# A change to a kernel

A Trainium2 kernel in raw Bass. Each change is traced through the code before it is run; then its result is given, and at the end why.

## The inputs

From the reference program:

~~~python
kernel_name = 'mk_gnn_resnorm_d2_gnn_r8_b1e5bc'
~~~

The reference program's inputs, by name, type and shape:

~~~text
x: float32 [6250, 128]
src: int32 [106250]
dst: int32 [106250]
edge_attr_64: float32 [106250, 64]
edge_weight: float32 [106250]
L0_gnn_w1: float32 [128, 128]
L0_gnn_w2: float32 [128, 128]
L0_gnn_a: float32 [1, 128]
L1_gnn_We1: float32 [64, 128]
L1_gnn_be1: float32 [128]
L1_gnn_We2: float32 [128, 128]
L1_gnn_be2: float32 [128]
L1_gnn_Wt: float32 [1, 128]
L1_gnn_bt: float32 [128]
L1_gnn_Wn1: float32 [256, 128]
L1_gnn_bn1: float32 [128]
L1_gnn_Wn2: float32 [128, 128]
L1_gnn_bn2: float32 [128]
~~~

## The kernel

This version passes the check below. Parts that the changes do not touch are left out, as marked.

~~~python
from contextlib import ExitStack
import concourse.bass as bass
from concourse import mybir
ALU = mybir.AluOpType
ACT = mybir.ActivationFunctionType
F32 = mybir.dt.float32
BF16 = mybir.dt.bfloat16
I32 = mybir.dt.int32
P = 128
C = 128
NODES = 6250
EDGES = 106250
HEADS = 8
HC = C // HEADS
DC = HEADS + 1
EC = 64
NB = -(-NODES // P)
NCH = 7
NC = NB // NCH
QE = 512
NQ = -(-EDGES // QE)
QP = NQ // 2
TAIL = EDGES - (NQ - 1) * QE
GQ, GT = 3, 12
NG = -(-NQ // GQ)
RG = 4
LASTQ = NQ - (NG - 1) * GQ
W = 64
NP = 6400
HALO = 2
BT = GT + 2 * HALO
LT_TILES = (NG - 1) * GT + BT
NO_NODE = 30000
BIG = float(2 ** 100)
EPS = 1e-5
RB = 4
assert NCH * NC == NB and 2 * QP == NQ and NQ % RB == 0
def is_int(v):
    return isinstance(v, int)
def need(eng, sem, value):
    if is_int(value) and value <= 0:
        return
    eng.wait_ge(sem, value)
def build(nc, x, src, dst, attr, ew, w1, w2, a, We1, be1, We2, be2, Wt, bt, Wn1, bn1, Wn2, bn2,
          hi_d, y_d, rel_d, scan_d, out):
    with ExitStack() as ctx:
        def sb(name, shape, dt=F32):
            return ctx.enter_context(nc.sbuf_tensor(name, shape, dt))
        def sem(name):
            return ctx.enter_context(nc.semaphore(name))
        T = sb("T", [P, 2 * NB, 3, C], BF16)
        acc = sb("acc", [P, 2, NP])
        L = sb("L", [P, RG, BT * HEADS])
        G = sb("G", [P, RG, GT * C])
        Dbc = sb("Dbc", [P, RG, GT * P], BF16)
        ohT = sb("ohT", [P, GQ, QE], BF16)
        oh = sb("oh", [P, GT * W])
        msg = sb("msg", [P, GT * C])
        V = sb("V", [P, GQ, QE])
        E = sb("E", [P, GQ, QE])
        Dsc = sb("Dsc", [BT, RG, P + 1])
        X16 = sb("X16", [BT, P])
        link = sb("link", [P, P + 1])
# ... lines 64 to 67 left out
        XM = sb("XM", [P, P])
        EXT = sb("EXT", [P, P])
        EXs = sb("EXs", [P, GT, DC])
        R64 = sb("R64", [P, NQ * 4])
        IDX = sb("IDX", [P, NQ * 4], I32)
        idx = sb("idx", [P, RG, GT], I32)
        baseR = sb("baseR", [1, NQ], I32)
        tabR = sb("tabR", [1, NQ], I32)
# ... lines 76 to 88 left out
        wN2 = sb("wN2", [P, C])
        bn1B = sb("bn1B", [P, C])
        bn2R = sb("bn2R", [1, C])
        st = sb("st", [P, NCH, 6])
        mv = sb("mv", [P, 2, NCH, 2])
        ve = sb("ve", [P, 2, NCH])
        sd = sb("sd", [P, 2, NCH])
        rs = sb("rs", [P, 2, NCH])
        nm = sb("nm", [P, 2, NCH])
        rd = sb("rd", [P, NCH, HEADS])
        TF = T[:, :, :, :].rearrange("p b k c -> p (b k c)").bitcast(F32)
        xN = TF[:, 0:NB * C].rearrange("p (b c) -> p b c", b=NB)
        xT = acc[:, 0, :]
        oh2 = acc[:, 1, 0:2 * QE]
        hjr = acc[:, 1, 2 * QE:2 * QE + 4 * 2 * C].rearrange("p (r b c) -> p r b c", r=4, b=2)
        D4i = G[0:QP, 0, 0:2 * QE].bitcast(I32).rearrange("p (k e) -> p k e", k=2)
        S4i = G[0:QP, 1, 0:2 * QE].bitcast(I32).rearrange("p (k e) -> p k e", k=2)
        D4 = G[0:QP, 2, 0:2 * QE].rearrange("p (k e) -> p k e", k=2)
        S4 = msg[0:QP, 0:2 * QE].rearrange("p (k e) -> p k e", k=2)
        DR = V[0:QP, 0:2, :]
        DS = oh2[0:QP, 0:2 * QE].rearrange("p (k e) -> p k e", k=2)
        P4i = E[0:QP, 0:2, :].bitcast(I32)
        D128 = Dbc[0:QP, 0, 0:2 * QE].rearrange("p (k e) -> p k e", k=2)
        B64i = sb("B64i", [QP, 2], I32)
        B64 = sb("B64", [QP, 2])
        front = oh[0:HALO, 0:P]
        back = oh[0:16, P:2 * P]
        hiS = G[:, 3, 0:8 * C].rearrange("p (r b c) -> p r b c", r=4, b=2)
        X1 = TF[:, 0:NB * C].rearrange("p (b c) -> p b c", b=NB)
        T2 = TF[:, NB * C:3 * NB * C]
        CW = NCH * C
        def chunk_buffers(at):
            return [T2[:, (at + i) * CW:(at + i + 1) * CW].rearrange("p (b c) -> p b c", b=NCH) for i in range(2)]
        xc = chunk_buffers(0)
        xs = chunk_buffers(2)
        yS = chunk_buffers(4)
        x1T = T2[:, 6 * CW:7 * CW]
        T3 = T2[:, 7 * CW:2 * NB * C]
        Yb = T3[:, 0:RB * QE].rearrange("p (r c) -> p r c", r=RB)
        ewB = T3[:, RB * QE:2 * RB * QE].rearrange("p (r c) -> p r c", r=RB)
        atB = T3[:, 2 * RB * QE:2 * RB * QE + RB * 4 * EC].rearrange("p (r c) -> p r c", r=RB)
        atS = msg[0:EC, 0:QE]
        r1S = msg[:, QE:2 * QE]
        twS = G[:, 0, 0:QE]
        efS = G[:, 0, QE:2 * QE]
        zS = G[:, 1, 0:QE]
        hS = G[:, 1, QE:2 * QE]
        ohB = G[:, 2, 0:4 * W]
        accH = acc[:, 0, :]
        accD = acc[0:DC, 1, :]
        ps = [ctx.enter_context(nc.psum_tensor(f"ps{i}", [P, 512], F32)) for i in range(8)]
        s_w = sem("weights_loaded")
        s_col = sem("columns_loaded")
        s_x = sem("x_loaded")
        s_fill = sem("fills_done")
        s_e = sem("edge_lists_loaded")
        s_row = sem("base_row_loaded")
        s_own = sem("vector_steps")
        s_tab = sem("block_columns_made")
        s_c = sem("constants_made")
        s_c2 = sem("constants_step")
        s_p = sem("prologue_vector_steps")
        s_xt = sem("x_transposed")
        s_xtc = sem("x_transposed_copied")
        s_hh = sem("projections_ready")
        s_hic = sem("hi_copied")
        s_h1 = sem("hj_first_parts")
        s_hr = sem("hj_remainders")
        s_h2 = sem("hj_second_parts")
        s_h3 = sem("hj_third_parts")
        s_odd = sem("odd_blocks_copied")
        s_hw = [sem(f"hi_written_{i}") for i in range(4)]
        s_et = sem("edge_lists_transposed")
        s_etc = sem("edge_lists_copied")
        s_sw = sem("scan_lists_written")
        s_zero = sem("accumulators_cleared")
        s_idx = sem("indices_staged")
        s_g = [sem(f"rows_gathered_{i}") for i in range(RG)]
        s_db = [sem(f"block_destinations_loaded_{i}") for i in range(RG)]
        s_ds = [sem(f"scan_destinations_loaded_{i}") for i in range(RG)]
        s_ohT = sem("block_onehots_ready")
        s_u = sem("sums_ready")
        s_v = sem("scaled_sums_ready")
        s_lk = sem("leaky_ready")
        s_log = sem("logits_ready")
        s_lc = sem("logits_copied")
        s_lt = sem("logits_transposed")
        s_lx = sem("links_spread")
        s_mask = sem("links_ready")
        s_r1 = sem("first_scan_done")
        s_sh1 = sem("carry_down_ready")
        s_r2 = sem("second_scan_done")
        s_r3 = sem("third_scan_done")
        s_sh2 = sem("carry_up_ready")
        s_r4 = sem("fourth_scan_done")
        s_xm = sem("max_subtracted")
        s_exp = sem("exponentials_ready")
        s_ext = sem("exponentials_transposed")
        s_exs = sem("exponentials_copied")
        s_oh = sem("window_onehots_ready")
        s_msg = sem("messages_ready")
        s_agg = sem("aggregates_ready")
        s_acc = sem("aggregates_added")
        s_m = {n: sem("mid_" + n) for n in ("gT", "dmax", "rd", "gat", "xs", "st", "mv", "ve", "sd", "rs", "nm",
                                            "x1", "xT", "xTc", "y", "ys", "cl")}
        s_mx = [sem(f"mid_x_loaded_{i}") for i in range(2)]
        s_yw = [sem(f"y_written_{i}") for i in range(2)]
        s_gy = [sem(f"y_gathered_{i}") for i in range(RB)]
        s_at = [sem(f"attributes_loaded_{i}") for i in range(RB)]
        s_ew = [sem(f"edge_weights_loaded_{i}") for i in range(RB)]
        s_b = {n: sem("edge_" + n) for n in ("at", "atc", "h1", "r1", "ef", "tw", "efs", "z", "zs", "h", "oh",
                                             "agg", "acc", "idx", "cl")}
        s_f = {n: sem("last_" + n) for n in ("o", "xs", "st", "mv", "ve", "sd", "rs", "nm", "x1")}
        s_out = [sem(f"output_written_{i}") for i in range(2)]
        s_passed = {n: sem("waits_passed_" + n) for n in ("sp", "pool", "pe")}
        ctx.enter_context(nc.allow_non_contiguous_dma(reason="a few hundred words in all"))
        block = ctx.enter_context(nc.Block())
        def pair_of(pair, part, blocks):
            flat = T[:, :, :, :].rearrange("p b k c -> p b (k c)")
            if is_int(pair):
                return flat[:, 4 * pair:4 * pair + 2 * blocks:2, part * C:(part + 1) * C]
            return flat[:, bass.ds(4 * pair, blocks, 2), part * C:(part + 1) * C]
        def passed(eng, name):
            eng.sem_inc(s_passed[name], 1)
        def quads(g):
            return LASTQ if is_int(g) and g == NG - 1 else GQ
        def run_steps(eng, step):
            for g in range(RG):
                step(g, g % RG, g // RG)
            turns = (NG - 1 - RG) // RG - 1
            with eng.Fori(0, turns) as k:
                for i in range(RG):
                    step(RG * k + RG + i, i, k + 1)
            for g in range(RG + RG * turns, NG + 2):
                step(g, g % RG, g // RG)
        def stage(g, lag):
            if is_int(g):
                return g - lag if 0 <= g - lag < NG else None
            return g - lag
        def later(q, lag):
            if is_int(q):
                return q - lag if 0 <= q - lag < NQ else None
            return q - lag
        def slot(r, k, lag):
            d = r - lag
            return d % RB, k + d // RB
        def run_edges(eng, edge):
            for q in range(2 * RB):
                edge(q, q % RB, q // RB)
            with eng.Fori(2, NQ // RB - 1) as k:
                for r in range(RB):
                    edge(k * RB + r, r, k)
            for q in range(NQ - RB, NQ + 4):
                edge(q, q % RB, q // RB)
        @block.sync
        def _(sp):
            sp.dma_start(W12[:, 0:C], w1).then_inc(s_w, 16)
            sp.dma_start(W12[:, C:2 * C], w2).then_inc(s_w, 16)
            FB = NB - 1
# ... lines 248 to 286 left out
            with sp.Fori(0, NB // 8) as k:
                for r in range(4):
                    sp.wait_ge(s_hic, 4 * k + r + 1)
                    sp.dma_start(hi_d[bass.ds((k * 8 + r * 2) * P, 2 * P), :].rearrange("(b p) c -> p b c", p=P),
                                 hiS[:, r, :, :]).then_inc(s_hw[r], 16)
            sp.wait_ge(s_hic, NB // 2 + 1)
# ... lines 293 to 297 left out
            def step(g, s, n):
                f = stage(g, 0)
                if f is not None:
                    need(sp, s_ohT, GQ * (f - RG + 1))
                    cnt = quads(f) * QE
                    sp.dma_start(Dbc[:, s, 0:cnt],
                                 rel_d[bass.ds(f * (GQ * QE), cnt)].rearrange("(o e) -> o e", o=1)
                                 .to_broadcast([P, cnt])).then_inc(s_db[s], 16)
                    need(sp, s_lx, f - RG + 1)
                    passed(sp, "sp")
                    sp.dma_start(Dsc[:, s, :], bass.AP(scan_d.tensor, f * (GT * P), [[P, BT], [1, P + 1]])
                                 ).then_inc(s_ds[s], 16)
            run_steps(sp, step)
            sp.wait_ge(s_acc, 2 * NQ)
            def load_x(c):
                if c >= NC:
                    return
                need(sp, s_m["xs"], c - 1)
                b1 = min((c + 1) * NCH, FB)
                if b1 < (c + 1) * NCH:
                    sp.dma_start(xc[c % 2][0:NODES - FB * P, NCH - 1, :], x[FB * P:NODES, :]).then_inc(s_mx[c % 2], 16)
                sp.dma_start(xc[c % 2][:, 0:b1 - c * NCH, :],
                             x[c * CW:b1 * P, :].rearrange("(b p) c -> p b c", p=P)).then_inc(s_mx[c % 2], 16)
            load_x(0)
            load_x(1)
            for c in range(NC):
                sp.wait_ge(s_m["ys"], c + 1)
                sp.dma_start(y_d[c * CW:(c + 1) * CW, :].rearrange("(b p) c -> p b c", p=P),
                             yS[c % 2]).then_inc(s_yw[c % 2], 16)
                load_x(c + 2)
            def load(q, r, last=False):
                need(sp, s_b["at"], q - RB + 1)
                need(sp, s_b["tw"], q - RB + 1)
                if not last:
                    sp.dma_start(atB[:, r, :].rearrange("p (t c) -> p t c", c=EC),
                                 attr[bass.ds(q * QE, QE), :].rearrange("(t p) c -> p t c", p=P)).then_inc(s_at[r], 16)
                    sp.dma_start(ewB[:, r, :], ew[bass.ds(q * QE, QE)].rearrange("(o e) -> o e", o=1)
                                 .to_broadcast([P, QE])).then_inc(s_ew[r], 16)
                    return
                full = TAIL // P
                e0 = q * QE
                sp.wait_ge(s_b["cl"], 1)
                sp.dma_start(atB[:, r, 0:full * EC].rearrange("p (t c) -> p t c", c=EC),
                             attr[e0:e0 + full * P, :].rearrange("(t p) c -> p t c", p=P)).then_inc(s_at[r], 16)
                sp.dma_start(atB[0:TAIL - full * P, r, full * EC:(full + 1) * EC],
                             attr[e0 + full * P:EDGES, :]).then_inc(s_at[r], 16)
                sp.dma_start(ewB[:, r, 0:TAIL], ew[e0:EDGES].rearrange("(o e) -> o e", o=1)
                             .to_broadcast([P, TAIL])).then_inc(s_ew[r], 16)
            for q in range(RB):
                load(q, q)
            with sp.Fori(0, NQ // RB - 2) as k:
                for r in range(RB):
                    load(k * RB + RB + r, r)
            for q in range(NQ - RB, NQ):
                load(q, q % RB, q == NQ - 1)
            for c in range(NC):
                sp.wait_ge(s_f["x1"], c + 1)
                b1 = min((c + 1) * NCH, FB)
                sp.dma_start(out[c * CW:b1 * P, :].rearrange("(b p) c -> p b c", p=P),
                             yS[c % 2][:, 0:b1 - c * NCH, :]).then_inc(s_out[c % 2], 16)
            last = yS[(NC - 1) % 2]
            sp.dma_start(out[FB * P:NODES, :], last[0:NODES - FB * P, NCH - 1, :]).then_inc(s_out[(NC - 1) % 2], 16)
            sp.wait_ge(s_out[0], 16 * ((NC + 1) // 2 + NC % 2))
            sp.wait_ge(s_out[1], 16 * (NC // 2 + 1 - NC % 2))
        @block.gpsimd
        def _(pool):
            pool.memset(ident[:, :], 0.0).then_inc(s_c2, 1)
            pool.memset(down[:, :], 0.0).then_inc(s_c2, 1)
            pool.memset(up[:, :], 0.0).then_inc(s_c2, 1)
            pool.memset(Aw[:, :], 1.0).then_inc(s_c2, 1)
            pool.memset(X16[:, :], 1.0).then_inc(s_c2, 1)
            pool.iota(iotaI[:, :], [[1, W]], base=0, channel_multiplier=0).then_inc(s_c2, 1)
            pool.iota(pI[:, :], [[1, 1]], base=0, channel_multiplier=1).then_inc(s_c2, 1)
            pool.wait_ge(s_c2, 7)
            for m, off in ((ident, 0), (down, HEADS), (up, -HEADS)):
                pool.affine_select(out=m[:, :], in_=m[:, :], compare_op=ALU.not_equal, fill=1.0, base=off,
                                   pattern=[[-1, P]], channel_multiplier=1).then_inc(s_c, 1)
            pool.affine_select(out=Aw[:, :], in_=Aw[:, :], compare_op=ALU.is_ge, fill=0.0, base=0,
                               pattern=[[-HC, HEADS]], channel_multiplier=1).then_inc(s_c2, 1)
            pool.affine_select(out=X16[:, :], in_=X16[:, :], compare_op=ALU.is_ge, fill=0.0, base=0,
                               pattern=[[1, P]], channel_multiplier=-HEADS).then_inc(s_c2, 1)
            pool.wait_ge(s_c2, 9)
            pool.affine_select(out=X16[:, :], in_=X16[:, :], compare_op=ALU.is_ge, fill=0.0, base=HEADS - 1,
                               pattern=[[-1, P]], channel_multiplier=HEADS).then_inc(s_c, 1)
            pool.affine_select(out=Aw[:, :], in_=Aw[:, :], compare_op=ALU.is_ge, fill=0.0, base=HC - 1,
                               pattern=[[HC, HEADS]], channel_multiplier=-1).then_inc(s_c, 1)
            for i in range(4):
                pool.wait_ge(s_hw[i], 16 * (NB // 8 + (i == 0)))
            pool.wait_ge(s_etc, 16)
            pool.wait_ge(s_sw, 16 * 6)
            def step(g, s, n):
                f = stage(g, 0)
                if f is None:
                    return
                pool.wait_ge(s_idx, f + 1)
                need(pool, s_msg, f - RG + 1)
                passed(pool, "pool")
                for t in range(quads(f) * 4):
                    pool.indirect_dma_start(
                        out=G[:, s, t * C:(t + 1) * C], out_offset=None, in_=hi_d[:, :],
                        in_offset=bass.IndirectOffsetOnAxis(ap=idx[:, s, t:t + 1], axis=0)).then_inc(s_g[s], 16)
            run_steps(pool, step)
            pool.wait_ge(s_yw[0], 16 * ((NC + 1) // 2))
            pool.wait_ge(s_yw[1], 16 * (NC // 2))
            def gather_y(q, r):
                pool.wait_ge(s_b["idx"], q + 1)
                need(pool, s_b["zs"], q - RB + 1)
                passed(pool, "pool")
                for t in range(4):
                    pool.indirect_dma_start(
                        out=Yb[:, r, t * C:(t + 1) * C], out_offset=None, in_=y_d[:, :],
                        in_offset=bass.IndirectOffsetOnAxis(ap=idx[:, r, t:t + 1], axis=0)).then_inc(s_gy[r], 16)
            for q in range(RB):
                gather_y(q, q)
            with pool.Fori(0, NQ // RB - 1) as k:
                for r in range(RB):
                    gather_y(k * RB + RB + r, r)
        U = ps[0:3]
        Lp, LTp, EXp, AG = ps[3], ps[4], ps[5], ps[6:8]
        shp = EXp[:, P:P + 2]
        @block.scalar
        def _(act):
            for c in range(NC):
                act.wait_ge(s_xt, c + 1)
                for i, w_ in ((0, 4), (1, 3)):
                    act.activation(xT[:, c * CW + i * 512:c * CW + i * 512 + w_ * P], ps[i][:, 0:w_ * P],
                                   ACT.Copy).then_inc(s_xtc, 1)
            def second_part(pair, r, blocks=2):
                act.wait_ge(s_hr, pair + 1)
                act.activation(pair_of(pair, 1, blocks), hjr[:, r, 0:blocks, :], ACT.Copy).then_inc(s_h2, 1)
            def first_parts(pair, r, k, blocks=2):
                act.wait_ge(s_hh, pair + 1)
                need(act, s_hw[r], 16 * k)
                src_ = ps[2 + r][:, 0:blocks * 2 * C].rearrange("p (b h c) -> p b h c", b=blocks, h=2)
                act.activation(hiS[:, r, 0:blocks, :], src_[:, :, 0, :], ACT.Copy).then_inc(s_hic, 1)
                act.activation(pair_of(pair, 0, blocks), src_[:, :, 1, :], ACT.Copy).then_inc(s_h1, 1)
            for r in range(4):
                first_parts(r, r, 0)
                if r:
                    second_part(r - 1, r - 1)
            with act.Fori(1, NB // 8) as k:
                for r in range(4):
                    first_parts(4 * k + r, r, k)
                    second_part(4 * k + r - 1, (r - 1) % 4)
            first_parts(NB // 2, 0, NB // 8, 1)
            second_part(NB // 2 - 1, 3)
            second_part(NB // 2, 0, 1)
            def stage_idx(f, s):
                cnt = quads(f) * 4
                act.activation(idx[:, s, 0:cnt], IDX[:, bass.ds(f * GT, cnt)], ACT.Copy).then_inc(s_idx, 1)
            act.wait_ge(s_etc, 16)
            for f in range(RG):
                stage_idx(f, f)
            def step(g, s, n):
                f, b, p = stage(g, 0), stage(g, 1), stage(g, 2)
                nq = quads(f) if f is not None else 0
                def scaled(j):
                    if j >= nq:
                        return
                    act.wait_ge(s_u, f * GQ + j + 1)
                    need(act, s_lk, (f - 1) * GQ + j + 1)
                    act.activation(V[:, j, :], U[j][:, :], ACT.Copy, scale=0.3).then_inc(s_v, 1)
                def keep(of, at, j):
                    if of is None or j >= quads(of):
                        return
                    act.wait_ge(s_log, of * GQ + j + 1)
                    logit = Lp[:, j * 32:(j + 1) * 32]
                    half = HALO * HEADS
                    if j == 0 and (not is_int(of) or of):
                        act.activation(L[:, (at - 1) % RG, BT * HEADS - half:BT * HEADS], logit[:, 0:half], ACT.Copy)
                    if j == GQ - 1:
                        act.activation(L[:, (at + 1) % RG, 0:half], logit[:, half:2 * half], ACT.Copy)
                    act.activation(L[:, at, half + j * 32:half + (j + 1) * 32], logit, ACT.Copy).then_inc(s_lc, 1)
                scaled(0)
                if f is not None and (not is_int(f) or f + RG < NG):
                    stage_idx(f + RG, s)
                if p is not None:
                    act.wait_ge(s_ext, p + 1)
                    need(act, s_agg, GQ * p)
                    act.activation(EXs[:, :, 1:DC],
                                   EXp[:, HALO * HEADS:(HALO + GT) * HEADS].rearrange("p (t h) -> p t h", h=HEADS),
                                   ACT.Copy).then_inc(s_exs, 1)
                if b is not None:
                    act.wait_ge(s_lx, b + 1)
                    need(act, s_r4, b)
                    act.activation(link[:, :], LTp[:, P:2 * P + 1], ACT.Copy, scale=BIG).then_inc(s_mask, 1)
                keep(b, (s - 1) % RG, 2)
                scaled(1)
                keep(f, s, 0)
                scaled(2)
                keep(f, s, 1)
                if b is not None:
                    act.wait_ge(s_xm, b + 1)
                    need(act, s_ext, b)
                    act.activation(EXT[:, :], XM[:, :], ACT.Exp).then_inc(s_exp, 1)
            run_steps(act, step)
            def scale_rows(c, S, src_x, dst_x):
                act.wait_ge(S["nm"], c + 1)
                for i in range(NCH):
                    ins = act.activation(dst_x[:, i, :], src_x[:, i, :], ACT.Identity,
                                         bias=nm[:, c % 2, i:i + 1], scale=rs[:, c % 2, i:i + 1])
                ins.then_inc(S["x1"], 1)
            def deviation(c, S):
                act.wait_ge(S["ve"], c + 1)
                act.activation(sd[:, c % 2, :], ve[:, c % 2, :], ACT.Sqrt).then_inc(S["sd"], 1)
            for c in range(NC + 1):
                if c < NC:
                    deviation(c, s_m)
                if c >= 1:
                    act.wait_ge(s_m["xT"], c)
                    need(act, s_m["y"], c - 1)
                    act.activation(x1T[:, 0:512], ps[2][:, :], ACT.Copy).then_inc(s_m["xTc"], 1)
                    act.activation(x1T[:, 512:CW], ps[3][:, 0:CW - 512], ACT.Copy).then_inc(s_m["xTc"], 1)
                if c < NC:
                    scale_rows(c, s_m, xs[c % 2], X1[:, c * NCH:(c + 1) * NCH, :])
            def stage_b(q, r):
                act.activation(idx[:, r, 0:4], IDX[:, bass.ds(q * 4, 4)], ACT.Copy).then_inc(s_b["idx"], 1)
            for q in range(RB):
                stage_b(q, q)
            def edge(q, r, k):
                z, e, h = later(q, 3), later(q, 2), later(q, 1)
                if z is not None:
                    act.wait_ge(s_b["zs"], z + 1)
                    need(act, s_b["agg"], z)
                    act.activation(hS, zS, ACT.Relu).then_inc(s_b["h"], 1)
                    if not is_int(z) or z + RB < NQ:
                        stage_b(z + RB, (r - 3) % RB)
                if e is not None:
                    rr, kk = slot(r, k, 2)
                    act.wait_ge(s_ew[rr], 16 * (kk + 1))
                    need(act, s_b["efs"], e)
                    act.activation(twS, ewB[:, rr, :], ACT.Sigmoid, bias=cols[:, 4:5],
                                   scale=cols[:, 3:4]).then_inc(s_b["tw"], 1)
                if h is not None:
                    act.wait_ge(s_b["h1"], h + 1)
                    need(act, s_b["ef"], h)
                    act.activation(r1S, ps[1][:, :], ACT.Relu, bias=cols[:, 1:2]).then_inc(s_b["r1"], 1)
            run_edges(act, edge)
            for c in range(NC):
                deviation(c, s_f)
                need(act, s_out[c % 2], 16 * (c // 2))
                scale_rows(c, s_f, xs[c % 2], yS[c % 2])
        @block.vector
        def _(dve):
            steps = [0]
            def settled(ins):
                steps[0] += 1
                ins.then_inc(s_own, 1)
                dve.wait_ge(s_own, steps[0])
            dve.memset(xN[:, NB - 1, :], 0.0).then_inc(s_fill, 1)
            settled(dve.memset(P4i[:, :, :], NO_NODE))
            dve.memset(D4i[:, 1, :], NO_NODE).then_inc(s_fill, 1)
            dve.memset(S4i[:, 1, :], 0).then_inc(s_fill, 1)
            dve.memset(P4i[0:1, 0, 0:1], -1).then_inc(s_fill, 1)
            dve.memset(T[W:P, 2 * NB - 1, :, :], 0.0).then_inc(s_fill, 1)
            dve.memset(front, -1.0).then_inc(s_fill, 1)
            dve.memset(back, -1.0).then_inc(s_fill, 1)
            dve.memset(xT[:, NB * C:NP], 0.0).then_inc(s_fill, 1)
            dve.memset(L[:, :, :], 0.0).then_inc(s_fill, 1)
            dve.memset(EXs[:, :, 0:1], 1.0).then_inc(s_fill, 1)
            dve.wait_ge(s_c, 5)
            dve.wait_ge(s_c2, 7)
            dve.tensor_copy(iotaF[:, :], iotaI[:, :])
            dve.tensor_copy(pF[:, :], pI[:, :])
            dve.wait_ge(s_col, 16 * 11)
            dve.tensor_scalar(Aw[:, :], Aw[:, :], cols[:, 0:1], None, ALU.mult)
            dve.wait_ge(s_row, 16)
            settled(dve.tensor_scalar(tabR[:, :], baseR[:, :], -W, None, ALU.bitwise_and))
# ... lines 566 to 580 left out
            def remainder(pair, r, blocks=2):
                dve.wait_ge(s_h1, pair + 1)
                hj = ps[2 + r][:, 0:blocks * 2 * C].rearrange("p (b h c) -> p b h c", b=blocks, h=2)[:, :, 1, :]
                dve.tensor_tensor(hjr[:, r, 0:blocks, :], hj, pair_of(pair, 0, blocks),
                                  ALU.subtract).then_inc(s_hr, 1)
            def third_part(pair, r, blocks=2):
                dve.wait_ge(s_h2, pair + 1)
                dve.tensor_tensor(pair_of(pair, 2, blocks), hjr[:, r, 0:blocks, :], pair_of(pair, 1, blocks),
                                  ALU.subtract).then_inc(s_h3, 1)
# ... lines 590 to 604 left out
            def block_onehot(f, s, n, j):
                if j == 0:
                    dve.wait_ge(s_db[s], 16 * (n + 1))
                need(dve, s_u, (f - 1) * GQ + j + 1)
                dve.tensor_scalar(ohT[:, j, :], Dbc[:, s, j * QE:(j + 1) * QE], pF[:, 0:1], None,
                                  ALU.is_equal).then_inc(s_ohT, 1)
            for j in range(GQ):
                block_onehot(0, 0, 0, j)
            def step(g, s, n):
                f, b, p, nx = stage(g, 0), stage(g, 1), stage(g, 2), stage(g, -1)
                nq = quads(f) if f is not None else 0
                nxq = quads(nx) if nx is not None else 0
                def leaky(j):
                    if j >= nq:
                        return
                    dve.wait_ge(s_v, f * GQ + j + 1)
                    need(dve, s_log, (f - 1) * GQ + j + 1)
                    dve.tensor_tensor(E[:, j, :], U[j][:, :], V[:, j, :], ALU.max).then_inc(s_lk, 1)
                def add(j):
                    if p is None or j >= quads(p):
                        return
                    dve.wait_ge(s_agg, p * GQ + j + 1)
                    need(dve, s_acc, 2 * (p * GQ + j))
                    base = dve.value_load(baseR[0:1, bass.ds(p * GQ + j, 1)], min_val=0, max_val=NODES - 1)
                    w_ = acc[:, 0, bass.ds(base, W)]
                    dve.tensor_tensor(w_, AG[j % 2][:, 0:W], w_, ALU.add).then_inc(s_acc, 1)
                    w_ = accD[:, bass.ds(base, W)]
                    dve.tensor_tensor(w_, AG[j % 2][0:DC, W:2 * W], w_, ALU.add).then_inc(s_acc, 1)
                def nxt(j):
                    if j < nxq:
                        block_onehot(nx, (s + 1) % RG, n + (s + 1) // RG, j)
                leaky(0)
                nxt(0)
                if p is not None:
                    dve.wait_ge(s_exs, p + 1)
                    need(dve, s_agg, GQ * p)
                    cnt = quads(p) * 4
                    ex = EXp[:, HALO * HEADS:(HALO + cnt) * HEADS]
                    dve.tensor_tensor(msg[:, 0:cnt * C].rearrange("p (a c) -> p a c", c=HC),
                                      ex.unsqueeze(2).to_broadcast([P, cnt * HEADS, HC]),
                                      G[:, (s - 2) % RG, 0:cnt * C].rearrange("p (a c) -> p a c", c=HC),
                                      ALU.mult).then_inc(s_msg, 1)
                leaky(1)
# ... lines 648 to 672 left out
                if b is not None:
                    need(dve, s_agg, GQ * b)
                    cnt = quads(b) * 4
                    dve.tensor_tensor(oh[:, 0:cnt * W].rearrange("p (t n) -> p t n", n=W),
                                      iotaF[:, :].unsqueeze(1).to_broadcast([P, cnt, W]),
                                      R64[:, bass.ds(b * GT, cnt)].unsqueeze(2).to_broadcast([P, cnt, W]),
                                      ALU.is_equal).then_inc(s_oh, 1)
            run_steps(dve, step)
            def moments(c, S):
                dve.wait_ge(S["xs"], c + 1)
                for i in range(NCH):
                    ins = dve.bn_stats(st[:, i, :], xs[c % 2][:, i, :])
                ins.then_inc(S["st"], 1)
                dve.wait_ge(S["st"], c + 1)
                need(dve, S["x1"], c - 1)
                for i in range(NCH):
                    ins = dve.bn_aggr(mv[:, c % 2, i, :], st[:, i, :])
                ins.then_inc(S["mv"], 1)
                dve.wait_ge(S["mv"], c + 1)
                dve.tensor_scalar(ve[:, c % 2, :], mv[:, c % 2, :, 1], EPS, None, ALU.add).then_inc(S["ve"], 1)
            def factors(c, S):
                dve.wait_ge(S["sd"], c + 1)
                dve.reciprocal(rs[:, c % 2, :], sd[:, c % 2, :]).then_inc(S["rs"], 1)
                dve.wait_ge(S["rs"], c + 1)
                dve.scalar_tensor_tensor(out=nm[:, c % 2, :], in0=mv[:, c % 2, :, 0], scalar=-1.0,
                                         in1=rs[:, c % 2, :], op0=ALU.mult, op1=ALU.mult).then_inc(S["nm"], 1)
            BANKS = ((0, 4), (4, NCH - 4))
# ... lines 700 to 733 left out
            def edge(q, r, k):
                g4, z, e = later(q, 4), later(q, 3), later(q, 2)
                t = later(q, 0)
                if g4 is not None:
                    dve.wait_ge(s_b["agg"], g4 + 1)
                    need(dve, s_b["acc"], g4)
                    base = dve.value_load(baseR[0:1, bass.ds(g4, 1)], min_val=0, max_val=NODES - 1)
                    w_ = accH[:, bass.ds(base, W)]
                    dve.tensor_tensor(w_, ps[4][:, 0:W], w_, ALU.add).then_inc(s_b["acc"], 1)
                if z is not None:
                    rr, kk = slot(r, k, 3)
                    dve.wait_ge(s_gy[rr], 64 * (kk + 1))
                    dve.wait_ge(s_b["z"], z + 1)
                    need(dve, s_b["h"], z)
                    dve.tensor_tensor(zS, ps[3][:, :], Yb[:, rr, :], ALU.add).then_inc(s_b["zs"], 1)
                    need(dve, s_b["agg"], z)
                    dve.tensor_tensor(ohB.rearrange("p (t n) -> p t n", n=W),
                                      iotaF[:, :].unsqueeze(1).to_broadcast([P, 4, W]),
                                      R64[:, bass.ds(z * 4, 4)].unsqueeze(2).to_broadcast([P, 4, W]),
                                      ALU.is_equal).then_inc(s_b["oh"], 1)
                if e is not None:
                    dve.wait_ge(s_b["ef"], e + 1)
                    dve.wait_ge(s_b["tw"], e + 1)
                    need(dve, s_b["z"], e)
                    dve.scalar_tensor_tensor(out=efS, in0=ps[2][:, :], scalar=cols[:, 2:3], in1=twS,
                                             op0=ALU.add, op1=ALU.mult).then_inc(s_b["efs"], 1)
                if t is not None:
                    dve.wait_ge(s_b["at"], t + 1)
                    need(dve, s_b["h1"], t)
                    dve.tensor_copy(atS, ps[0][0:EC, :]).then_inc(s_b["atc"], 1)
                if is_int(q) and q == NQ - 2:
                    dve.wait_ge(s_b["tw"], NQ - RB)
                    dve.memset(atB[:, RB - 1, :], 0.0)
                    dve.memset(ewB[:, RB - 1, :], 0.0).then_inc(s_b["cl"], 1)
            run_edges(dve, edge)
            for c in range(NC + 1):
                if c < NC:
                    dve.wait_ge(s_f["o"], c + 1)
                    need(dve, s_f["x1"], c - 1)
                    for k, (b0, n) in enumerate(BANKS):
                        ins = dve.scalar_tensor_tensor(
                            out=xs[c % 2][:, b0:b0 + n, :].rearrange("p b c -> p (b c)"),
                            in0=X1[:, c * NCH + b0:c * NCH + b0 + n, :].rearrange("p b c -> p (b c)"), scalar=2.0,
                            in1=ps[2 * (c % 2) + k][:, 0:n * C], op0=ALU.mult, op1=ALU.add)
                    ins.then_inc(s_f["xs"], 1)
                    moments(c, s_f)
                    factors(c, s_f)
        @block.tensor
        def _(pe):
            pe.wait_ge(s_c, 5)
            pe.wait_ge(s_x, 16 * (NC + 1))
            for c in range(NC):
                need(pe, s_xtc, 2 * c)
                for i in range(NCH):
                    ins = pe.transpose(ps[i // 4][:, (i % 4) * P:(i % 4 + 1) * P], xN[:, c * NCH + i, :],
                                       ident[:, :])
                ins.then_inc(s_xt, 1)
            pe.wait_ge(s_p, 1)
            for i in range(16):
                lst, k, j = i // 8, i // 4 % 2, i % 4
                need(pe, s_etc, i - 1)
                pe.transpose(ps[6 + i % 2][:, 0:QP], (DR, S4)[lst][:, k, j * P:(j + 1) * P],
                             ident[0:QP, 0:QP]).then_inc(s_et, 1)
            pe.wait_ge(s_xtc, 2 * NC)
            pe.wait_ge(s_fill, 10)
            pe.wait_ge(s_w, 32)
            for b in range(NB):
                pair, r = b // 2, b // 2 % 4
                if b % 2 == 0:
                    need(pe, s_hr, pair - 3)
                c0 = b % 2 * 2 * C
                ins = pe.matmul(ps[2 + r][:, c0:c0 + 2 * C], xT[:, b * C:(b + 1) * C], W12[:, :],
                                start=True, stop=True)
                if b % 2 == 1 or b == NB - 1:
                    ins.then_inc(s_hh, 1)
            pe.wait_ge(s_hr, NB // 2 + 1)
            def step(g, s, n):
                f, b, p = stage(g, 0), stage(g, 1), stage(g, 2)
                nq = quads(f) if f is not None else 0
                def sums(j):
                    if j >= nq:
                        return
                    if j == 0:
                        pe.wait_ge(s_g[s], 192 * n + 64 * nq)
                    q = f * GQ + j
                    pe.wait_ge(s_ohT, q + 1)
                    need(pe, s_lk, (f - 1) * GQ + j + 1)
                    col = pe.value_load(tabR[0:1, bass.ds(q, 1)], min_val=0, max_val=(2 * NB - 1) * 3 * C)
                    for i in range(4):
                        t = 4 * j + i
                        pe.matmul(U[j][:, i * P:(i + 1) * P], G[:, s, t * C:(t + 1) * C], ident[:, :],
                                  is_transpose=True, start=(i == 0), stop=False, skip_group_check=True)
                    for part in range(3):
                        ins = pe.matmul(U[j][:, :], flatT[:, bass.ds(col + part * C, C)], ohT[:, j, :],
                                        start=False, stop=(part == 2), skip_group_check=True)
                    ins.then_inc(s_u, 1)
                def logits(of, j):
                    if of is None or j >= quads(of):
                        return
                    pe.wait_ge(s_lk, of * GQ + j + 1)
                    need(pe, s_lc, of * GQ + j)
                    for i in range(4):
                        c0 = j * 32 + i * HEADS
                        ins = pe.matmul(Lp[:, c0:c0 + HEADS], E[:, j, i * P:(i + 1) * P], Aw[:, :],
                                        start=True, stop=True)
                    ins.then_inc(s_log, 1)
                def aggregate(j):
                    if p is None or j >= quads(p):
                        return
                    if j == 0:
                        pe.wait_ge(s_oh, p + 1)
                        pe.wait_ge(s_msg, p + 1)
                        pe.wait_ge(s_exs, p + 1)
                    need(pe, s_acc, 2 * (p * GQ + j - (j > 0)))
                    for i in range(4):
                        t = 4 * j + i
                        pe.matmul(AG[j % 2][:, 0:W], msg[:, t * C:(t + 1) * C], oh[:, t * W:(t + 1) * W],
                                  start=(i == 0), stop=(i == 3))
                    for i in range(4):
                        t = 4 * j + i
                        ins = pe.matmul(AG[j % 2][0:DC, W:2 * W], EXs[:, t, :],
                                        oh[:, t * W:(t + 1) * W], start=(i == 0), stop=(i == 3))
                    ins.then_inc(s_agg, 1)
                sums(0)
                if p is not None:
                    pe.wait_ge(s_exp, p + 1)
                    need(pe, s_msg, p)
                    pe.transpose(EXp[:, 0:P], EXT[:, :], ident[:, :]).then_inc(s_ext, 1)
                bs, bn_ = (s - 1) % RG, n + (s - 1) // RG
                if b is not None:
                    pe.wait_ge(s_ds[bs], 16 * (bn_ + 1))
                    need(pe, s_xm, b)
                    pe.matmul(LTp[:, P:2 * P + 1], X16[:, :], Dsc[:, bs, :], start=True, stop=True).then_inc(s_lx, 1)
                logits(b, 2)
                sums(1)
                logits(f, 0)
                sums(2)
                if b is not None:
                    last = is_int(b) and b == NG - 1
                    pe.wait_ge(s_lc, NQ if last else (b + 1) * GQ + 1)
                    pe.wait_ge(s_mask, b + 1)
                    pe.transpose(LTp[:, 0:P], L[:, bs, :], ident[:, :]).then_inc(s_lt, 1)
                aggregate(0)
                if b is not None:
                    pe.wait_ge(s_r1, b + 1)
                    need(pe, s_msg, b)
                    pe.matmul(shp[:, 0:1], down[:, :], R1[:, P - 1:P], start=True, stop=True).then_inc(s_sh1, 1)
                logits(f, 1)
                aggregate(1)
                if b is not None:
                    pe.wait_ge(s_r3, b + 1)
                    pe.matmul(shp[:, 1:2], up[:, :], R3[:, 0:1], start=True, stop=True).then_inc(s_sh2, 1)
                aggregate(2)
            pe.wait_ge(s_tab, 1)
            pe.wait_ge(s_odd, 32)
            flatT = T[:, :, :, :].rearrange("p b k c -> p (b k c)")
            run_steps(pe, step)
            pe.wait_ge(s_acc, 2 * NQ)
            def bank(first, i):
                return ps[first + i // 4][:, (i % 4) * P:(i % 4 + 1) * P]
            for c in range(NC + 1):
# ... lines 895 to 913 left out
            def edge(q, r, k):
# ... lines 915 to 938 left out
                if t is not None:
                    last = is_int(t) and t == NQ - 1
                    pe.wait_ge(s_at[r], 16 * (k + 1) + 16 * last)
                    need(pe, s_b["atc"], t)
# ... lines 943 to 956 left out
_INS = ["x", "src", "dst", "edge_attr_64", "edge_weight", "L0_gnn_w1", "L0_gnn_w2", "L0_gnn_a", "L1_gnn_We1",
        "L1_gnn_be1", "L1_gnn_We2", "L1_gnn_be2", "L1_gnn_Wt", "L1_gnn_bt", "L1_gnn_Wn1", "L1_gnn_bn1",
        "L1_gnn_Wn2", "L1_gnn_bn2"]
def kernel(**inputs):
# ... lines 961 to 965 left out
    for name in _INS:
        v = np.ascontiguousarray(inputs[name])
        arrays[f"in_{name}"] = v
        args.append(nc.dram_tensor(f"in_{name}", v.shape, mybir.dt.from_np(v.dtype), kind="ExternalInput").ap())
    hi_d = nc.dram_tensor("hi_rows", (NB * P, C), F32, kind="Internal").ap()
    y_d = nc.dram_tensor("y_rows", (NB * P, C), F32, kind="Internal").ap()
    rel_d = nc.dram_tensor("block_destinations", (NQ * QE,), BF16, kind="Internal").ap()
    scan_d = nc.dram_tensor("scan_destinations", (HALO * P + NQ * QE + 16 * P,), F32, kind="Internal").ap()
    out = nc.dram_tensor("out", (NODES, C), F32, kind="ExternalOutput").ap()
# ... lines 975 to 978 left out
~~~

## The check

Each version is built for the chip and then run in the instruction-level simulator with its race detector on. The run must end, and the outputs must be finite and agree with the reference within bounds. A version can fail by a data race, a semaphore race, a deadlock, NaN or inf, wrong values, a read of memory that it has not written, or a refusal by the build. The simulator fills memory that was never written with NaN and refuses most reads of bytes that still belong to an earlier tile.

## Change 1, to the kernel above

~~~diff
--- before.py
+++ after.py
@@ -163,7 +163,7 @@
         s_sw = sem("scan_lists_written")
         s_zero = sem("accumulators_cleared")
         s_idx = sem("indices_staged")
-        s_g = [sem(f"rows_gathered_{i}") for i in range(RG)]
+        s_g = [[sem(f"rows_gathered_{i}_{j}") for j in range(GQ)] for i in range(RG)]
         s_db = [sem(f"block_destinations_loaded_{i}") for i in range(RG)]
         s_ds = [sem(f"scan_destinations_loaded_{i}") for i in range(RG)]
         s_ohT = sem("block_onehots_ready")
@@ -395,7 +395,7 @@
                 for t in range(quads(f) * 4):
                     pool.indirect_dma_start(
                         out=G[:, s, t * C:(t + 1) * C], out_offset=None, in_=hi_d[:, :],
-                        in_offset=bass.IndirectOffsetOnAxis(ap=idx[:, s, t:t + 1], axis=0)).then_inc(s_g[s], 16)
+                        in_offset=bass.IndirectOffsetOnAxis(ap=idx[:, s, t:t + 1], axis=0)).then_inc(s_g[s][t // 4], 16)
             run_steps(pool, step)
             pool.wait_ge(s_yw[0], 16 * ((NC + 1) // 2))
             pool.wait_ge(s_yw[1], 16 * (NC // 2))
@@ -813,8 +813,7 @@
                 def sums(j):
                     if j >= nq:
                         return
-                    if j == 0:
-                        pe.wait_ge(s_g[s], 192 * n + 64 * nq)
+                    pe.wait_ge(s_g[s][j], 64 * (n + 1))
                     q = f * GQ + j
                     pe.wait_ge(s_ohT, q + 1)
                     need(pe, s_lk, (f - 1) * GQ + j + 1)
~~~

### Trace

1. The diff, hunk by hunk.
 - Declaration: `s_g` goes from 4 semaphores (one per slot of `G`) to 4 x 3, one per slot and quad.
 - Pool step: gather `t` into `G[:, s, t*C:(t+1)*C]`, with offsets from `idx[:, s, t:t+1]`, now increments `s_g[s][t // 4]`.
 - PE `sums(j)`: the wait at `j == 0` for `192 * n + 64 * nq` is removed. Each `j` waits for `s_g[s][j]` to reach `64 * (n + 1)`.

2. Semaphore space. Scalars and lists up to `s_ds` give 41, the next 23 give 64, `s_m` 81, `s_mx`/`s_yw` 85, `s_gy`/`s_at`/`s_ew` 97, `s_b` 112, `s_f` 121, `s_out` 123, `s_passed` 126. Eight more make 134, below the 256 on the core, of which some are reserved. The build likely has room.

3. Counts. NQ = 208, NG = 70, LASTQ = 1. `turns` = (70-1-4)//4 - 1 = 15, so the Fori covers g = 4..63 and the tail g = 64..71.
 - g = 0: `s` = 0, `n` = 0; each of `s_g[0][0..2]` gets 4 x 16 = 64, and the waits ask 64.
 - g = 33: `s` = 1, `n` = 8; the waits ask 576, which is nine uses of 64.
 - g = 69: `s` = 1, `n` = 17, one quad; `s_g[1][0]` reaches 64 x 18 = 1152, and `sums(1)`, `sums(2)` return before waiting.
 Indices stay in 0..2, since `t // 4` is at most 11 // 4 = 2. The counts agree.

4. Can increments of a later group meet an earlier wait? Group f+4 gathers only after `need(pool, s_msg, f - RG + 1)`, so msg of group f is done. That msg waits on `s_exs`, after `s_ext`, after a PE transpose at step f+2, behind all of PE's waits for group f. Every wait demands the full total of four gathers, the form the DMA page calls sound. No overlap of generations arises.

5. Are the PE reads of `G` covered? `sums(j)` reads `t = 4*j + i`, exactly the columns counted by `s_g[s][j]`. DVE's msg reads `G[:, (s - 2) % RG, ...]` after `s_exs` at p+1, which descends from PE work following `sums(0..2)` of group p. Those reads have their data.

6. The removed wait also covered all twelve gathers before the first `s_u` of a group. Who relies on that for `idx`, which the gathers read as offsets? ACT's step runs `scaled(0)` and then `if f is not None and (not is_int(f) or f + RG < NG): stage_idx(f + RG, s)`. The latter writes `idx[:, s, 0:12]`, the same slot that group f's gathers read.

7. Trace of g = 0. Pool waits for `s_idx` >= 1 and issues t = 0..11, reading `idx[:, 0, 0..11]`. Of the gathers' semaphores, PE in `sums(0)` waits only for `s_g[0][0]` >= 64, meaning t = 0..3 have landed, then increments `s_u` to 1. ACT's `scaled(0)` waits for `s_u` >= 1, writes V and increments `s_v`. It then writes `idx[:, 0, 0:12]` with group 4's indices. Gathers t = 4..11 were issued after t = 3 on Pool, and nothing ACT has waited for includes their completion, or even their issue.

8. Does another wait close it? The other wait in `scaled(0)` is `need(act, s_lk, (f - 1) * GQ + 1)`, which speaks of group f-1 and is skipped at f = 0. `s_ext`, `s_lx`, `scaled(1)` and `scaled(2)` stand after `stage_idx` in ACT's program. ACT's earlier waits in the step before concern group f-1 or older. Pool's `s_idx` wait orders the staging before its own gathers only, not the next staging after them. Before the change, `s_u` = 1 implied `s_g[0]` >= 192, hence all twelve gathers complete; that link is gone.

9. Could the order of gathers save it? Completion of t = 3 says nothing of the later t = 4..11. The DMA page says two DMAs through the same engine are not ordered, and the ordering a kernel author has is the completion semaphore. The same gap recurs at a middle trip: at g = 33 the write for group 37 meets quads 1 and 2 of group 33. From g = 66 no staging follows, so that part of the tail is free of it.

10. The left-out DVE lines 648-672 cannot restore the order, since ACT's printed program has no wait between `scaled(0)` and `stage_idx`, and `s_u` comes from printed PE lines. Unordered offset reads of `idx` against the ACT write exist from g = 0, and the race detector should meet them before any wrong rows reach an output comparison. Counts and space are clean, so the forecast is a data race on `idx`.

Verdict before the run: it fails with a data race (chance of passing: 5 in 100).

### Result

The version failed with a data race.

~~~text
RaceCondition: Single-core race (core 0)
WRITE(idx) without proper synchronization with prior op READ(idx) that updates rows_gathered_0_1 to 16, but this WRITE only waited on rows_gathered_0_1 >= 0.
Prior Instruction I-460 :  PL DMACopy out=[dt.float32@G_set+512:[[6144, 128], [1, 128]]] in=[dt.float32@hi_rows_set:[[128, 6272], [1, 128]], dt.int32@idx_set+4:[[48, 128], [1, 1]], R[Pool_last_index_458]] queue=qPoolDynamic mode=Copy oob_is_err=True cce_op=AluOpType.bypass single_packet=False ant_dge_precooked=False  update:S[rows_gathered_0_1]+=16
Current Instruction I-1291 : ACT Activation out=[dt.int32@idx_set:[[48, 128], [1, 12]]] in=[dt.int32@IDX_set+48:[[832, 128], [1, 12]], 0, 1, 0] func=ActivationFunctionType.Copy  update:S[indices_staged]++1
~~~

## Trying a fix

Step 7 found this fault: I-460 is gather t = 4 of group 0 (`idx_set+4`, `G_set+512`, `rows_gathered_0_1` to 16), and I-1291 is `stage_idx(4, 0)`, reading `IDX_set+48`. The staging has to follow `scaled(2)`, whose `s_u` wait covers all three quads.

~~~diff
--- before.py
+++ after.py
@@ -470,6 +470,4 @@
                     act.activation(L[:, at, half + j * 32:half + (j + 1) * 32], logit, ACT.Copy).then_inc(s_lc, 1)
                 scaled(0)
-                if f is not None and (not is_int(f) or f + RG < NG):
-                    stage_idx(f + RG, s)
                 if p is not None:
                     act.wait_ge(s_ext, p + 1)
@@ -486,4 +484,6 @@
                 keep(f, s, 0)
                 scaled(2)
+                if f is not None and (not is_int(f) or f + RG < NG):
+                    stage_idx(f + RG, s)
                 keep(f, s, 1)
                 if b is not None:
~~~

Every group followed by a staging has three quads, so `scaled(2)` waits for `s_u` >= 3f + 3. PE reaches that count only after its three full waits of `64 * (n + 1)`. No semaphore or count is added. Group f + 4 alone needs the later `s_idx`, and step f of PE does not depend on it, so no wait cycle arises. What remains is an order in a left-out line that leaned on the old wait. Chance of passing: 92 in 100.

The patched version passed the check.

The pass confirms that staging behind `scaled(2)` orders the rewrite of `idx` after all twelve gathers; the patched version was not run on a chip. It cures the fault and keeps the per-quad waits. Given up is the chance to stage group f + 4 before the sums of quads 1 and 2 of group f are ready. No other printed place needs mending: the first `stage_b` calls also follow the last groups' `s_u` waits.

## Why change 1 failed

The deciding rule is on the Trainium skill's DMA page: the full completion increment shows that a DMA has landed, and the end of one quad's gathers says nothing of later ones. Before the change, `pe.wait_ge(s_g[s], 192 * n + 64 * nq)` stood before a group's first `s_u` and so shielded the index slot. On a chip, a late gather could fetch rows by group 4's indices, giving wrong sums; not run there.

The trace in hindsight. The forecast was right, by the real cause. Steps 6 to 8 decided it, and they hold: step 6 found the rewrite of the slot, step 7 ran group 0, and step 8 ruled out ACT's other waits.

Recounted: 126 semaphores before and 134 after; `turns` = 15; waits of 576 at g = 33 and 1152 at g = 69; last staging at g = 65. Step 10 set the left-out DVE lines aside with a reason from printed lines, so the forecast did not rest on them. The failing run stopped at group 0 and did not show the middle-trip race at g = 33; the patched version orders that pair too.

To carry over. When one wait for a whole batch of DMAs is split into waits per part, list every later read or write that relied on the old wait, directly or through another engine's semaphore, including rewrites of the gathers' index buffer, and check that it still follows the completion of every part whose bytes it touches.
